# A change to a kernel

A Trainium2 kernel in Tile for eight cores. Each change is traced through the code before it is run; then its result is given, and at the end why.

## The inputs

From the reference program:

~~~python
kernel_name = 'mk_macaron_d1_jaxref_r8_ecfd3b'
~~~

The reference program's inputs, by name, type and shape, before any split over the cores:

~~~text
L0_attn_x: bfloat16 [8, 256, 128]
L0_attn_Wq: bfloat16 [512, 128]
L0_attn_Wk: bfloat16 [512, 128]
L0_attn_Wv: bfloat16 [1024, 128]
L0_attn_Wg: bfloat16 [1024, 128]
L0_attn_Wo: bfloat16 [128, 1024]
L0_attn_gn_weight: bfloat16 [1024]
L0_attn_gn_bias: bfloat16 [1024]
L0_ffn_ln1_g: bfloat16 [128]
L0_ffn_ln1_b: bfloat16 [128]
L0_ffn_w_qkv: bfloat16 [128, 384]
L0_ffn_b_qkv: bfloat16 [384]
L0_ffn_w_o: bfloat16 [128, 128]
L0_ffn_b_o: bfloat16 [128]
L0_ffn_ln2_g: bfloat16 [128]
L0_ffn_ln2_b: bfloat16 [128]
L0_ffn_gate_w: bfloat16 [128, 8]
L0_ffn_gate_b: bfloat16 [8]
L0_ffn_W1: bfloat16 [8, 128, 512]
L0_ffn_b1: bfloat16 [8, 512]
L0_ffn_W2: bfloat16 [8, 512, 128]
L0_ffn_b2: bfloat16 [8, 128]
~~~

## The kernel

This version passes the check below. Parts that the changes do not touch are left out, as marked.

~~~python
from types import SimpleNamespace
import numpy as np
import ml_dtypes
import concourse.bass as bass
import concourse.tile as tile
from concourse import mybir
F32 = mybir.dt.float32
BF = mybir.dt.bfloat16
I32 = mybir.dt.int32
AF = mybir.ActivationFunctionType
ALU = mybir.AluOpType
AX = mybir.AxisListType
# ... lines 13 to 15 left out
CF = 0.25
KB = 1.0 / (128.0 * CF)
# ... lines 18 to 37 left out
def kernel(tc, ins, outs):
    nc = tc.nc
    out = outs[0]
    I = {k.replace("L0_", ""): v for k, v in ins.items()}
    with tc.sbuf_pool(name="w", bufs=1) as W, tc.sbuf_pool(name="act", bufs=1) as P, \
# ... lines 43 to 47 left out
            return PA.tile([128, 1024], dt, tag="A", name=f"pa{cnt[0]}")
        def pb(dt=F32, n=512):
            cnt[0] += 1
            return PB.tile([128, n], dt, tag="B", name=f"pb{cnt[0]}")
# ... lines 52 to 54 left out
        def wt(shape, dt, name):
            return W.tile(shape, dt, name=name)
        with tc.manual_schedule():
            body(nc, tc, I, W, R2, RH, pa, pb, sb, wt)
# ... lines 59 to 62 left out
                    cc.remote_dma_broadcast_einops(every[:, :, a, :], x3[:, 128 * a:128 * a + 128],
                                                   remote_sem=cc.sems[a], repeat="R p f -> S p R f")
                for a in range(2):
                    cc.wait_inc(cc.sems[a], 16, acquire=[every[:, :, a, :]])
        nc.sync.dma_start(out=out[:, :, :].rearrange("r (p a) d -> p r a d", a=2), in_=every[:])
def body(nc, tc, I, W, R2, RH, pa, pb, sb, wt):
    V, S, G, T = nc.vector, nc.scalar, nc.gpsimd, nc.tensor
    with tc.manual_schedule():
        S.preload_act_table_set("natural_log_exp_and_others")
        tab_d = nc.inline_tensor(_tables(), name="tab_d")
        x0 = wt([128, 2, 128], BF, "x0")
        vb = wt([128, 8], BF, "vb")
        vg = wt([8, 2, 128], BF, "vg")
# ... lines 76 to 82 stand in the diff
        gb_bc = wt([128, 8], BF, "gb_bc")
        b2r = wt([8, 128], BF, "b2r")
        nv = wt([128, 8, 128], BF, "nv")
        wqT = wt([128, 2, 2, 512], BF, "wqT")
        wgT = wt([128, 1024], BF, "wgT")
        tab = wt([128, 4, 2, 2, 256], BF, "tab")
        woT = wt([128, 8, 128], BF, "woT")
        def ld(dst, src):
            nc.sync.dma_start(out=dst, in_=src)
        def ldv(c0, name, n=1):
            nc.sync.dma_start(out=vb[:, c0:c0 + n], in_=I[name].rearrange("(c p) -> p c", p=128),
                              allow_slow_non_contiguous=True)
        def ldt(dst, name):
            nc.sync.dma_start_transpose(out=dst, in_=I[name][:, :])
        def ldw1(e, n):
            e = slice(e, e + n)
            nc.sync.dma_start(out=w1[:, e], in_=I["ffn_W1"][e].rearrange("e d f -> d e f"))
# ... lines 100 to 109 stand in the diff
        def ldtab(ot):
            nc.sync.dma_start(out=tab[:, ot].rearrange("p b c t -> p (b c t)"), in_=tab_d[:, 1024 * ot:1024 * ot + 1024])
        ones = wt([128, 128], BF, "ones")
        m16 = wt([128, 16], BF, "m16")
        ident = wt([128, 128], BF, "ident")
        epsc = wt([128, 2], F32, "epsc")
        warm = wt([128, 512], BF, "warm")
        M4 = wt([128, 4, 128], BF, "M4")
        m4 = wt([128, 4], BF, "m4")
        cen = wt([128, 128], BF, "cen")
        identf = wt([128, 128], F32, "identf")
        cmask = wt([128, 128], BF, "cmask")
        sel = wt([128, 8, 128], BF, "sel")
        ebig = wt([128, 8, 128], BF, "ebig")
        v9s = [wt([128, 2, 16, 9], BF, f"v9_{i}") for i in range(2)]
        safes = [wt([128, 2, 128], BF, f"safe{i}") for i in range(2)]
        V.memset(ones[:], 1.0)
        def c_m16():
            G.affine_select(out=m16[:], in_=ones[:, 0:16], pattern=[[-8, 16]], compare_op=ALU.is_ge, fill=0.0, base=0,
                            channel_multiplier=1)
            G.affine_select(out=m16[:], in_=m16[:], pattern=[[8, 16]], compare_op=ALU.is_ge, fill=0.0, base=7,
                            channel_multiplier=-1)
        def c_id():
            G.affine_select(out=ident[:], in_=ones[:], pattern=[[-1, 128]], compare_op=ALU.is_equal, fill=0.0, base=0,
                            channel_multiplier=1)
# ... lines 135 to 140 stand in the diff
            V.tensor_reduce(out=m4[:], in_=m16[:].rearrange("p (g j) -> p j g", j=4), axis=AX.X, op=ALU.max)
            V.tensor_copy(M4[:], m4[:].unsqueeze(2).to_broadcast([128, 4, 128]))
        def heat(n):
            if n:
                wp = pb()
                T.matmul(wp[:], lhsT=warm[:, 0:128], rhs=warm[:], start=True, stop=True)
        vc = wt([128, 7], F32, "vc")
        def col(i):
            return vc[:, i:i + 1]
        def c_vb():
            V.tensor_copy(vc[:, 0:5], vb[:, 0:5])
        def c_v9(n):
            G.memset(v9s[n][:], 1.0)
        def c_idf():
            G.tensor_copy(identf[:], ident[:])
        def c_cen():
            G.tensor_scalar_add(cen[:], ident[:], -1.0 / 128)
        def c_lc():
            G.tensor_copy(vc[:, 5:7], vb[:, 5:7])
            G.tensor_scalar_mul(bkb[:], vb[:, 6:7], KB)
            G.tensor_scalar(LC[:], cen[:], col(5), bkb[:], ALU.mult, ALU.add)
        def c_cb(i):
            c = (4, 6, 7)[i]
            G.tensor_copy(cb_[:, i, :], vb[:, c:c + 1].to_broadcast([128, 128]))
        def c_safe(n):
            G.memset(safes[n][:], 0.0)
        def c_gwg():
            G.tensor_scalar_mul(gwg[:], gw_b[:], col(5))
        def c_ebig():
            G.memset(ebig[:], 0.0)
            G.memset(ebig[:].rearrange("p h c -> p (h c)")[:, 0:1024:129], 1.0 / 128)
        def c_sel():
            G.affine_select(out=sel[:], in_=ones[:].unsqueeze(1).to_broadcast([128, 8, 128]),
                            pattern=[[-1, 8], [0, 128]], compare_op=ALU.is_equal, fill=0.0, base=0,
                            channel_multiplier=1)
        def c_cmask():
            G.affine_select(out=cmask[:], in_=ones[:], pattern=[[1, 128]], compare_op=ALU.is_ge, fill=0.0, base=0,
                            channel_multiplier=-1)
        def copy(eng, dst, src, bias=None):
            if eng is S:
                S.copy(dst, src) if bias is None else S.activation(dst, src, AF.Identity, bias=bias)
            else:
                eng.tensor_copy(dst, src) if bias is None else eng.tensor_scalar_add(dst, src, bias)
        w1a = wt([128, 8, 512], BF, "w1a")
        LC = wt([128, 128], BF, "LC")
        bkb = wt([128, 1], F32, "bkb")
        gwg = wt([128, 8], F32, "gwg")
        bobs = wt([128, 264], F32, "bobs")
        bobc, bob, gbb = bobs[:, 0:128], bobs[:, 128:256], bobs[:, 256:264]
        woc = wt([128, 128], BF, "woc")
        cb_ = wt([128, 3, 128], BF, "colb")
# ... lines 192 to 200 stand in the diff
        def woce(eng):
            copy(eng, woc[:], pp["woc"][:, 0:128])
        def smallm():
            pp["small"] = ps = pb()
            T.matmul(ps[:, 0:128], lhsT=cb_[:, 0, :], rhs=woc[:], start=True, stop=False)
            T.matmul(ps[:, 0:128], lhsT=cb_[:, 2, :], rhs=cen[:], start=False, stop=True)
            T.matmul(ps[:, 128:256], lhsT=cb_[:, 0, :], rhs=wo_f[:], start=True, stop=False)
            T.matmul(ps[:, 128:256], lhsT=cb_[:, 2, :], rhs=ident[:], start=False, stop=True)
            T.matmul(ps[:, 256:264], lhsT=cb_[:, 1, :], rhs=gw_b[:], start=True, stop=False)
            T.matmul(ps[:, 256:264], lhsT=ident[:], rhs=gb_bc[:], start=False, stop=True)
        def smalle(eng):
            copy(eng, bobs[:], pp["small"][:, 0:264])
# ... lines 213 to 216 left out
        def rotw(w, s, eng):
            o = wqT[:, w, 0, :].rearrange("p (b s i) -> p b s i", s=2, i=32)
            r = wqT[:, w, 1, :].rearrange("p (b s i) -> p b s i", s=2, i=32)
            copy(eng, r[:, :, s, :], o[:, :, 1 - s, :])
        def wvm(half):
            pp["wv", half] = ps = pb()
            for h in range(4):
                T.matmul(ps[:, 128 * h:128 * h + 128], lhsT=nv[:, 4 * half + h, :], rhs=cen[:], start=True, stop=True)
        def wve(half, eng):
            copy(eng, wvT[:, 4 * half:4 * half + 4, :].rearrange("p a b -> p (a b)"), pp["wv", half][:])
        def gnm():
            pp["gn"] = ps = pb(BF, 1024)
            for i in range(2):
                T.transpose(ps[:, 8 * i:8 * i + 8], vg[:, i, :], ident[0:8, 0:8])
        def gne(eng):
            copy(eng, gnc[:].rearrange("p a b -> p (a b)"), pp["gn"][:, 0:16])
        def wosc(i, k, eng):
            hs = slice(4 * k, 4 * k + 4)
            dst = (wow, wob)[i]
            eng.tensor_tensor(out=dst[:, hs], in0=woT[:, hs],
                              in1=gnc[:, i, hs].unsqueeze(2).to_broadcast([128, 4, 128]), op=ALU.mult)
# ... lines 238 to 246 left out
        def ffn(xin, n, last):
            q_ = lambda a: slice(128 * a, 128 * a + 128)
# ... lines 249 to 263 left out
            def rl1():
                rstd(r1[:], mv[:, :, 1])
            def hn(a):
                V.tensor_scalar(h[:, a, :], xin[:, a, :], mv[:, a, 0:1], r2[:, a:a + 1], ALU.subtract, ALU.mult)
            def ht(a):
                hp[a] = pb(BF, 1024)
                T.transpose(hp[a][:, 0:128], h[:, a, :], ident[:])
            def hte(a, eng):
                if eng is S:
                    S.activation(hT[:, q_(a)], hp[a][:, 0:128], AF.Identity, bias=col(1), scale=col(0))
                else:
                    V.tensor_scalar(hT[:, q_(a)], hp[a][:, 0:128], col(0), col(1), ALU.mult, ALU.add)
            def mask_q(a, eng):
                eng.tensor_tensor(out=q4[:, a], in0=M4[:], in1=qs[:, q_(a)].unsqueeze(1).to_broadcast([128, 4, 128]),
                                  op=ALU.mult)
            def qm(a):
                qp[a] = pb()
                T.matmul(qp[a][:, 0:128], lhsT=wqkv[:, 0:128], rhs=hT[:, q_(a)], start=True, stop=True)
# ... lines 282 to 286 left out
            def vm(a):
                if a == 0:
                    qp["v"] = pa()
                T.matmul(qp["v"][:, 512 * a:512 * a + 128], lhsT=hT[:, q_(a)], rhs=wqkv[:, 256:384], start=True,
                         stop=True)
            def xpv(a, eng):
                eng.tensor_scalar(xp[:, a, :], xin[:, a, :], mv[:, a, 0:1], r1[:, a:a + 1], ALU.subtract, ALU.mult)
            def qe(a, eng):
                copy(eng, qs[:, q_(a)], qp[a][:, 0:128], col(2))
            def ke(a, eng):
                copy(eng, kT[:, q_(a)], qp["k"][:, 512 * a:512 * a + 128])
            def ve(a, eng):
                copy(eng, v9[:, a, :, 0:8], qp["v"][:, 512 * a:512 * a + 128].rearrange("p (h d) -> p h d", d=8))
            PT = shared["PT"]
            on = sb([128, 2, 128], BF, "on")
# ... lines 302 to 306 left out
            def sc(c):
                a, hg, kt = c // 4, (c // 2) % 2, c % 2
                sps[c] = sp = pa()
                for i in range(2):
                    g = 2 * hg + i
                    ps = slice(32 * g, 32 * g + 32)
                    T.matmul(sp[:, 512 * i:512 * i + 512], lhsT=kT[ps, q_(kt)],
                             rhs=q4[ps, a].rearrange("p h q -> p (h q)"), start=True, stop=True)
# ... lines 315 to 327 left out
            def avn(a, hg):
                v = avs[a][:, 0:144].rearrange("p (h c) -> p h c", c=9)
                hs = slice(8 * hg, 8 * hg + 8)
                rc = sb([128, 8], F32, "rcf")
                V.reciprocal(rc[:], v[:, hs, 8])
                V.tensor_tensor(out=on[:, a, 64 * hg:64 * hg + 64].rearrange("p (h c) -> p h c", c=8),
                                in0=v[:, hs, 0:8], in1=rc[:].unsqueeze(2).to_broadcast([128, 8, 8]), op=ALU.mult)
            def select(a, hs):
                V.copy_predicated(on[:, a, hs], fl[:, 0:1].to_broadcast([128, hs.stop - hs.start]), safe[:, a, hs])
            bd = {}
            def bound1():
                aq = sb([128, 2], F32, "aq")
                V.tensor_reduce(out=aq[:, 0:1], in_=qs[:], axis=AX.X, op=ALU.max, apply_absolute_value=True)
                V.tensor_reduce(out=aq[:, 1:2], in_=kT[:], axis=AX.X, op=ALU.max, apply_absolute_value=True)
                bd["pr"] = sb([128, 128], BF, "pr")
                V.tensor_scalar(bd["pr"][:], ones[:], aq[:, 0:1], aq[:, 1:2], ALU.mult, ALU.mult)
            def bound2m():
                bd["bp"] = bp = pb()
                T.matmul(bp[:, 0:16], lhsT=bd["pr"][:], rhs=m16[:], start=True, stop=True)
# ... lines 347 to 350 left out
            def fallback():
                rv = nc.values_load(fl[0:1, 0:1], min_val=0, max_val=1)
                with tc.If(rv != 0):
                    with tc.For_i(0, 16) as hd:
# ... lines 355 to 357 left out
                        V.tensor_tensor(out=km[:], in0=kT[:], in1=m16[:, bass.ds(hd, 1)].to_broadcast([128, 256]),
                                        op=ALU.mult)
# ... lines 360 to 384 left out
            def o_e(a, eng):
                copy(eng, oT[:, q_(a)], ops[a][:, 0:128])
            def xpc_(a, eng):
                eng.tensor_tensor(out=xpc[:, a, :], in0=xp[:, a, :], in1=bobc, op=ALU.add)
            def bx_(eng):
                eng.tensor_tensor(out=bx[:], in0=xp[:], in1=bob.unsqueeze(1).to_broadcast([128, 2, 128]), op=ALU.add)
                eng.tensor_scalar_mul(bx[:], bx[:], 0.5)
                eng.tensor_tensor(out=bx[:], in0=bx[:], in1=xin[:], op=ALU.add)
# ... lines 393 to 398 left out
            def sq(a, eng):
# ... lines 400 to 402 left out
                else:
                    ys[a] = sb([128, 128], F32, "ys")
                    V.tensor_copy(ys[a][:], yT[a][:, 0:128])
                    V.tensor_tensor(out=sy[a][:], in0=ys[a][:], in1=ys[a][:], op=ALU.mult)
# ... lines 407 to 409 left out
            def rs(a):
                rb[a] = sb([128, 128], F32, "rb")
                rstd(rb[a][:], yT[a][:, 128:256], 1.0 / 128)
            def hfe(a):
                hf[a] = sb([128, 128], F32, "hf")
                V.tensor_tensor(out=hf[a][:], in0=yT[a][:, 0:128], in1=rb[a][:], op=ALU.mult)
            def hbe(a, eng):
                hb[a] = sb([128, 128], BF, "hb")
                copy(eng, hb[a][:], hf[a][:], CF)
# ... lines 419 to 423 left out
            def gate1(a):
                gt[a] = sb([128, 16], F32, "lg")
                V.tensor_tensor(out=gt[a][:, 0:8], in0=lp[a][:, 256:264], in1=gbb, op=ALU.add)
# ... lines 427 to 431 left out
            def gate2(a):
                em = sb([128, 8], F32, "em")
                V.scalar_tensor_tensor(em[:], gt[a][:, 0:8], gt[a][:, 9:10], ge[a][:, 0:8], ALU.is_ge, ALU.mult)
                den = sb([128, 1], F32, "den")
                V.tensor_scalar(den[:], ge[a][:, 9:10], 2.0, 2.0, ALU.mult, ALU.add)
# ... lines 437 to 441 left out
            def base1(a):
                T.transpose(lp[a][0:8, 128:256], ew[a][:], identf[:])
# ... lines 444 to 449 left out
            def base2(a):
                T.matmul(lp[a][:, 0:128], lhsT=oT[:, q_(a)], rhs=wo_f[:], start=True, stop=False)
                T.matmul(lp[a][:, 0:128], lhsT=ewT[a][:], rhs=b2r[:], start=False, stop=True)
            def base2e(a):
                V.scalar_tensor_tensor(acc[:, a, :], lp[a][:, 0:128], 0.5, bx[:, a, :], ALU.mult, ALU.add)
            up, hid, dn, wh = {}, {}, {}, {}
# ... lines 456 to 459 left out
            def ewbe(u):
                wh[u] = sb([128, 2, 128], BF, "wh")
                V.scalar_tensor_tensor(wh[u][:], wh["p", u][:, 0:256].rearrange("p (e q) -> p e q", e=2), 0.5,
                                       hb[1][:].unsqueeze(1).to_broadcast([128, 2, 128]), ALU.mult, ALU.mult)
            def up_(a, u):
                up[a, u] = p = pa()
                for i in range(2):
                    rhs = wh[u][:, i, :] if a == 1 and u >= 2 else hb[a][:]
                    for j in range(4):
                        T.matmul(p[:, 512 * i + 128 * j:512 * i + 128 * j + 128],
                                 lhsT=w1a[:, 2 * u + i, :].rearrange("p (c j) -> p j c", j=4)[:, j, :], rhs=rhs,
                                 start=True, stop=True)
# ... lines 472 to 480 stand in the diff
                joined = a == 1 and u >= 2
                first = joined and "j" not in dn
                if not joined or first:
                    dn[a, u] = pb()
                    if first:
                        dn["j"] = dn[a, u]
                p = dn["j"] if joined else dn[a, u]
                for i in range(2):
                    for j in range(4):
                        end = j == 3 and (i == 1 and not first)
                        T.matmul(p[:, 0:128] if joined else p[:, q_(i)], lhsT=hid[a, u][:, i, 128 * j:128 * j + 128],
                                 rhs=w2[:, 2 * u + i, j, :], start=(first and i == 0 and j == 0) if joined else j == 0,
                                 stop=end if joined else j == 3)
            res = acc if not last else wt([128, 256], BF, "mine")
            def comb(a, e):
                dst = acc[:, a, :]
                if last and e == 7:
                    dst = res[:, q_(a)]
                V.scalar_tensor_tensor(dst, dn[a, e // 2][:, q_(e % 2)], ew[a][:, e:e + 1], acc[:, a, :], ALU.mult,
                                       ALU.add)
            def fin():
                V.tensor_tensor(out=res[:, q_(1)] if last else acc[:, 1, :], in0=dn["j"][:, 0:128], in1=acc[:, 1, :],
                                op=ALU.add)
            return SimpleNamespace(**locals())
        def retention(x1):
# ... lines 506 to 514 left out
            og = sb([128, 8, 256], BF, "og")
# ... lines 516 to 522 left out
            def hn(a):
                V.tensor_scalar(h[:, a, :], x1[:, a, :], mv[:, a, 0:1], rr[:, a:a + 1], ALU.subtract, ALU.mult)
            def ht(a):
                hp[a] = pb(BF, 1024)
                T.transpose(hp[a][:, 0:128], h[:, a, :], ident[:])
            def hte(a, eng):
                copy(eng, hT[:, a:256:2], hp[a][:, 0:128])
            tmps, rps, sps = {}, {}, {}
            def rotm(ot, w):
                rps[ot, w] = ps = pb()
                for c in range(2):
                    T.matmul(ps[:, 256 * c:256 * c + 256], lhsT=wqT[:, w, c, 128 * ot:128 * ot + 128], rhs=hT[:],
                             start=True, stop=True)
            def rotv(ot, w):
                if ot not in tmps:
                    tmps[ot] = sb([128, 2, 2, 256], BF, "rtmp")
                V.tensor_tensor(out=tmps[ot][:, w], in0=rps[ot, w][:].rearrange("p (c t) -> p c t", c=2),
                                in1=tab[:, ot, w], op=ALU.mult)
            def rota(ot, w, eng):
                eng.tensor_tensor(out=qk[:, ot, w], in0=tmps[ot][:, w, 0, :], in1=tmps[ot][:, w, 1, :], op=ALU.add)
            gps, vps = {}, {}
            def gm(i):
                gps[i] = ps = pb()
                for k in range(2):
                    T.matmul(ps[:, 256 * k:256 * k + 256], lhsT=wgT[:, 256 * i + 128 * k:256 * i + 128 * k + 128],
                             rhs=hT[:], start=True, stop=True)
            def ge(i):
                S.activation(sg[:, 2 * i:2 * i + 2, :].rearrange("p a t -> p (a t)"), gps[i][:], AF.Silu)
            def vm(c, a):
                vps[c, a] = ps = pb()
                T.matmul(ps[:], lhsT=hT[:, 128 * a:128 * a + 128],
                         rhs=wvT[:, 4 * c:4 * c + 4, :].rearrange("p a b -> p (a b)"), start=True, stop=True)
            def ve(c, a, eng):
                copy(eng, vt[:, a, 4 * c:4 * c + 4, :].rearrange("p a b -> p (a b)"), vps[c, a][:])
            def score(ot):
                ps = pa()
                for i in range(2):
                    rs_ = slice(64 * i, 64 * i + 64)
                    T.matmul(ps[:, 512 * i:512 * i + 256], lhsT=qk[rs_, ot, 1, 0:128], rhs=qk[rs_, ot, 0, :],
                             start=True, stop=True)
                for i in range(2):
                    rs_ = slice(64 * i, 64 * i + 64)
                    T.matmul(ps[:, 512 * i + 256:512 * i + 384], lhsT=qk[rs_, ot, 1, 128:256],
                             rhs=qk[rs_, ot, 0, 128:256], start=True, stop=True)
                sps[ot] = ps[:].rearrange("p (h b t) -> p h b t", h=2, b=4)
            def mask(ot, eng):
                dst = ST[:, 2 * ot:2 * ot + 2, 0:3:2, :]
                if eng is V:
                    V.tensor_tensor(out=dst, in0=sps[ot][:, :, 0:3:2, :],
                                    in1=cmask[:].unsqueeze(1).unsqueeze(1).to_broadcast([128, 2, 2, 128]), op=ALU.mult)
                else:
                    S.copy(dst, sps[ot][:, :, 0:3:2, :])
                    for i in range(2):
                        G.affine_select(out=ST[:, 2 * ot + i, 0:3:2, :], in_=ST[:, 2 * ot + i, 0:3:2, :],
                                        pattern=[[0, 2], [1, 128]], compare_op=ALU.is_ge, fill=0.0, base=0,
                                        channel_multiplier=-1)
            def offd(ot, eng):
                copy(eng, ST[:, 2 * ot:2 * ot + 2, 1, :], sps[ot][:, :, 1, :])
            ops = {}
            def outp(ot):
                ps = pb()
                for i in range(2):
                    hd = 2 * ot + i
                    T.matmul(ps[:, 256 * i:256 * i + 256], lhsT=vt[:, 0, hd, :],
                             rhs=ST[:, hd, 0:2, :].rearrange("p a t -> p (a t)"), start=True, stop=True)
                    T.matmul(ps[:, 256 * i + 128:256 * i + 256], lhsT=vt[:, 1, hd, :], rhs=ST[:, hd, 2, :],
                             start=False, stop=True, skip_group_check=True)
                ops[ot] = ps
            def square(ot):
                ps = ops[ot]
                S.activation(sqo[:, 2 * ot:2 * ot + 2, :].rearrange("p a t -> p (a t)"), ps[:], AF.Square)
            def ogm(ot):
                ps = ops[ot]
                V.tensor_tensor(out=og[:, 2 * ot:2 * ot + 2, :].rearrange("p a t -> p (a t)"), in0=ps[:],
                                in1=sg[:, 2 * ot:2 * ot + 2, :].rearrange("p a t -> p (a t)"), op=ALU.mult)
            pvs, r8s, prs = {}, {}, {}
            def var(half, k):
                if k == 0:
                    pvs[half] = pb()
                for hd in (4 * half + 2 * k, 4 * half + 2 * k + 1):
                    T.matmul(pvs[half][:, 0:256], lhsT=ebig[:, hd, :], rhs=sqo[:, hd, :], start=(hd == 4 * half),
                             stop=(hd == 4 * half + 3))
            def rnorm(half):
                lv = sb([128, 256], F32, "lv")
                S.activation(lv[:], pvs[half][:, 0:256], AF.Ln, bias=epsc[:, 0:1])
                r8s[half] = r8 = sb([128, 256], BF, "r8")
                S.activation(r8[:], lv[:], AF.Exp, scale=-0.5)
            def bcast(half):
                prs[half] = pr = pa()
                for k in range(4):
                    T.matmul(pr[:, 256 * k:256 * k + 256], lhsT=sel[:, 4 * half + k, :], rhs=r8s[half][:], start=True,
# ... lines 614 to 623 stand in the diff
                if fst:
                    yp[a] = pb()
                srcs, wts = (sg, wob) if bias else (u, wow)
                for hd in (2 * q, 2 * q + 1):
                    T.matmul(yp[a][:, 0:128], lhsT=srcs[:, hd, a:256:2], rhs=wts[:, hd, :], start=fst,
                             stop=not bias and hd == 7)
                    fst = False
            def fin(a):
                V.tensor_add(x2[:, a, :], yp[a][:, 0:128], x1[:, a, :])
            return SimpleNamespace(**locals())
        A = ffn(x0, 0, False)
        R = retention(A.acc)
        B = ffn(R.x2, 1, True)
        body.x3 = B.res
        c_warm()
# ... lines 639 to 644 stand in the diff
        A.st(1)
# ... lines 646 to 695 stand in the diff
        c_vb()
        A.hte(0, V)
        A.hte(1, V)
        A.km(0)
        A.km(1)
        A.qm(0)
        A.qm(1)
        heat(1)
# ... lines 704 to 724 stand in the diff
        A.sc(2)
# ... lines 726 to 744 stand in the diff
        A.bound2e()
        smalle(V)
# ... lines 747 to 773 stand in the diff
        w1m(4)
        A.avn(1, 0)
        A.hfe(0)
        A.select(1, slice(0, 64))
# ... lines 778 to 816 stand in the diff
        A.dn_(0, 0)
        A.base2e(0)
        A.hbe(1, V)
        A.gate1(1)
        A.act(0, 3, 0)
        A.act(0, 2, 0)
        A.gexp(1)
        A.dn_(0, 3)
        A.up_(1, 0)
        A.act(1, 0, 0)
        A.comb(0, 0)
        A.comb(0, 1)
        A.comb(0, 2)
# ... lines 830 to 888 stand in the diff
        R.hte(1, S)
        heat(1)
        S.preload_act_table_set("silu_and_others")
        wve(0, S)
        R.hte(0, V)
        R.rotm(0, 1)
        R.rotv(0, 1)
        R.rotm(1, 1)
        R.rotm(0, 0)
        R.gm(2)
        R.ge(2)
        R.rotv(0, 0)
        R.rota(0, 0, G)
        R.rota(0, 1, V)
# ... lines 903 to 910 stand in the diff
        R.ve(0, 0, S)
        R.rotv(1, 1)
# ... lines 913 to 918 stand in the diff
        R.ge(3)
        R.ve(0, 1, S)
        R.rotv(2, 0)
        R.mask(0, V)
        R.rota(2, 0, V)
        R.offd(0, V)
        R.rotv(2, 1)
        R.score(1)
        R.offd(1, S)
# ... lines 928 to 959 stand in the diff
        R.square(2)
# ... lines 961 to 991 stand in the diff
        B.rl2(0)
        B.st(1)
# ... lines 994 to 1010 stand in the diff
        B.ve(1, S)
        B.qe(1, S)
        B.ve(0, S)
# ... lines 1014 to 1023 stand in the diff
        B.bound2e()
        B.sc(2)
        B.ex(2)
        B.sc(3)
        B.av(0, 0)
        B.ex(3)
        B.sc(4)
        B.avn(0, 0)
        B.av(0, 1)
        B.fallback()
        B.xpv(0, G)
        B.xpc_(0, V)
        B.avn(0, 1)
        B.select(0, slice(0, 128))
        B.ex(4)
        B.sc(6)
        B.sc(5)
        B.ex(6)
        B.ex(5)
        B.o_T(0)
        B.y_0(0)
        B.o_e(0, V)
        B.y_T(0)
        B.sq(0, S)
# ... lines 1048 to 1057 stand in the diff
        B.up_(0, 0)
        B.gate1(0)
        B.act(0, 0, 0)
        B.gexp(0)
        B.av(1, 1)
# ... lines 1063 to 1134 stand in the diff
~~~

## The check

Each version is built for the chip and then run in the instruction-level simulator with its race detector on. The run must end, and the outputs must be finite and agree with the reference within bounds. A version can fail by a data race, a semaphore race, a deadlock, NaN or inf, wrong values, a read of memory that it has not written, or a refusal by the build. The simulator fills memory that was never written with NaN and refuses most reads of bytes that still belong to an earlier tile. Tile gives a tile its slot at its first write; tiles of one tag take their slots in the order in which the code first writes them, while other ready work may be reordered; a deadlock over slots is found when the kernel is built. The race detector takes semaphore waits and drains, with what follows from them, as order. Queue order serves between TensorE's matmuls and transposes, except in the row-tile case below; on another engine it does not order a compute instruction's write after an earlier compute instruction's read, whatever the distance. It also counts as data races, when nothing orders them, two engines on one PSUM bank and 32-partition quadrant, reads included; two matmuls from different row tiles of one tiling mode into one bank and quadrant; and two Pool instructions in which different Q7 cores both read or both write the same 16 partitions, the cores being counted from each operand's start partition. A wait on an engine's compute instruction covers its earlier compute instructions. Most reads of SBUF or PSUM bytes last written under another tensor's name are refused, padding included.

## Change 1, to the kernel above

~~~diff
--- before.py
+++ after.py
@@ -76,7 +76,7 @@
         wqkv = wt([128, 384], BF, "wqkv")
         w1 = wt([128, 8, 512], BF, "w1")
         w2 = wt([128, 8, 4, 128], BF, "w2")
-        b1b = wt([128, 8, 512], BF, "b1b")
+        b1r = wt([1, 8, 512], BF, "b1r")
         woTf = wt([128, 128], BF, "woTf")
         wo_f = wt([128, 128], BF, "wo_f")
         gw_b = wt([128, 8], BF, "gw_b")
@@ -100,10 +100,8 @@
         def ldw2(e, n):
             e = slice(e, e + n)
             nc.sync.dma_start(out=w2[:, e], in_=I["ffn_W2"][e].rearrange("e (p j) d -> p e j d", j=4))
-        def ldb1(e, n):
-            nc.sync.dma_start(out=b1b[:, e:e + n, :].rearrange("p e f -> p (e f)"),
-                              in_=I["ffn_b1"][e:e + n].rearrange("e f -> (e f)").rearrange("(o n) -> o n", o=1)
-                              .to_broadcast([128, 512 * n]))
+        def ldb1():
+            nc.sync.dma_start(out=b1r[:], in_=I["ffn_b1"].rearrange("(o e) f -> o e f", o=1))
         def ldgb():
             nc.sync.dma_start(out=gb_bc[:],
                               in_=I["ffn_gate_b"].rearrange("(o d) -> o d", o=1).to_broadcast([128, 8]))
@@ -135,6 +133,9 @@
         def c_eps():
             V.memset(epsc[:, 0:1], EPS)
             V.memset(epsc[:, 1:2], EPS * EPS)
+        kbr = wt([1, 128], BF, "kbr")
+        def c_kb():
+            G.memset(kbr[:], KB)
         def c_warm():
             V.memset(warm[:], 0.0)
         def c_M4():
@@ -192,9 +193,10 @@
         pp = {}
         def w1m(e):
             pp["w1", e] = ps = pb()
-            T.matmul(ps[:], lhsT=LC[:], rhs=w1[:, e, :], start=True, stop=True)
-        def w1e(e):
-            V.scalar_tensor_tensor(w1a[:, e, :], b1b[:, e, :], KB, pp["w1", e][:], ALU.mult, ALU.add)
+            T.matmul(ps[:], lhsT=LC[:], rhs=w1[:, e, :], start=True, stop=False)
+            T.matmul(ps[:], lhsT=kbr[:], rhs=b1r[:, e, :], start=False, stop=True)
+        def w1e(e, eng):
+            copy(eng, w1a[:, e, :], pp["w1", e][:])
         def wocm():
             pp["woc"] = ps = pb()
             T.matmul(ps[:, 0:128], lhsT=woTf[:], rhs=cen[:], start=True, stop=True)
@@ -472,9 +474,11 @@
                 hid[a, u] = RH.tile([128, 2, 512], BF, name="hid")
             def act(a, u, split):
                 hflat = hid[a, u][:].rearrange("p e f -> p (e f)")
-                if split:
+                if split == 1:
                     S.activation(hid[a, u][:, 0, :], up[a, u][:, 0:512], AF.Relu)
                     V.tensor_scalar_max(hid[a, u][:, 1, :], up[a, u][:, 512:1024], 0.0)
+                elif split == 2:
+                    V.tensor_scalar_max(hflat, up[a, u][:], 0.0)
                 else:
                     S.activation(hflat, up[a, u][:], AF.Relu)
             def dn_(a, u):
@@ -614,10 +618,14 @@
                              stop=True)
             def unorm(half, k):
                 pr = prs[half]
-                hs = slice(4 * half + 2 * k, 4 * half + 2 * k + 2)
-                V.tensor_tensor(out=u[:, hs, :].rearrange("p a t -> p (a t)"),
-                                in0=og[:, hs, :].rearrange("p a t -> p (a t)"),
-                                in1=pr[:, 512 * k:512 * k + 512], op=ALU.mult)
+                if half == 0:
+                    hs = slice(2 * k, 2 * k + 2)
+                    V.tensor_tensor(out=u[:, hs, :].rearrange("p a t -> p (a t)"),
+                                    in0=og[:, hs, :].rearrange("p a t -> p (a t)"),
+                                    in1=pr[:, 512 * k:512 * k + 512], op=ALU.mult)
+                else:
+                    V.tensor_tensor(out=u[:, 4:8, k:256:2], in0=og[:, 4:8, k:256:2],
+                                    in1=pr[:].rearrange("p (h t) -> p h t", t=256)[:, :, k:256:2], op=ALU.mult)
             yp = [None, None]
             def proj(a, bias, q):
                 fst = yp[a] is None
@@ -639,6 +647,9 @@
         heat(1)
         heat(0)
         c_m16()
+        c_M4()
+        heat(0)
+        heat(1)
         c_v9(0)
         heat(0)
         ld(x0[:], I["attn_x"][0].rearrange("(p a) d -> p a d", a=2))
@@ -646,50 +657,43 @@
         c_eps()
         A.rl2(1)
         heat(1)
-        heat(1)
         A.st(0)
-        c_M4()
         c_id()
-        c_cen()
         A.rl2(0)
-        heat(0)
         heat(0)
         ldv(5, "ffn_ln2_g")
         ldv(7, "ffn_b_o")
+        ldv(2, "ffn_b_qkv", 3)
         ldv(1, "ffn_ln1_b")
         ldv(0, "ffn_ln1_g")
-        ldv(2, "ffn_b_qkv", 3)
-        c_cb(0)
         ld(wqkv[:], I["ffn_w_qkv"][:, :])
         ldw1(0, 4)
+        ldgb()
         ldv(6, "ffn_ln2_b")
         ldt(wqT[:, 0, 0, :], "attn_Wq")
-        ldb1(0, 4)
-        ld(gw_b[:], I["ffn_gate_w"][:, :])
-        ldgb()
+        ldb1()
         ldw1(4, 2)
         ld(wo_f[:], I["ffn_w_o"][:, :])
         ldt(woTf[:], "ffn_w_o")
+        ld(gw_b[:], I["ffn_gate_w"][:, :])
         ldw2(0, 4)
         ldw1(6, 2)
+        ldtab(1)
         ld(nv[:], I["attn_Wv"].rearrange("(a p) i -> p a i", p=128))
-        ldtab(1)
+        ldt(wgT[:], "attn_Wg")
+        ld(b2r[:], I["ffn_b2"][:, :])
+        ld(vg[:, 0, :], I["attn_gn_weight"].rearrange("(a b) -> a b", b=128))
+        ldtab(2)
         ld(vg[:, 1, :], I["attn_gn_bias"].rearrange("(a b) -> a b", b=128))
-        ldt(wgT[:], "attn_Wg")
-        ldb1(4, 2)
-        ld(b2r[:], I["ffn_b2"][:, :])
         ldt(wqT[:, 1, 0, :], "attn_Wk")
         ldtab(0)
         ldw2(4, 4)
-        ldb1(6, 2)
-        ldtab(2)
-        ld(vg[:, 0, :], I["attn_gn_weight"].rearrange("(a b) -> a b", b=128))
         ldt(woT[:], "attn_Wo")
+        c_cen()
         c_cb(2)
         c_lc()
         A.hn(0)
         A.ht(0)
-        A.rl1()
         A.hn(1)
         A.ht(1)
         heat(1)
@@ -704,21 +708,24 @@
         A.vm(0)
         A.vm(1)
         A.ke(1, S)
+        A.rl1()
         A.ke(0, S)
         A.ve(0, S)
         A.ve(1, S)
-        A.xpv(1, V)
         A.qe(0, V)
         A.mask_q(0, V)
         A.qe(1, V)
+        A.bound1()
+        A.xpv(1, V)
         c_cb(1)
+        c_cb(0)
+        A.mask_q(1, G)
         c_safe(0)
-        A.mask_q(1, G)
-        A.bound1()
         heat(1)
         A.sc(0)
         A.ex(0)
         A.sc(1)
+        c_kb()
         w1m(0)
         w1m(1)
         A.ex(1)
@@ -726,19 +733,19 @@
         heat(1)
         A.ex(2)
         A.bound2m()
-        w1e(0)
-        w1e(1)
+        w1e(0, V)
+        w1e(1, V)
         A.sc(3)
         wocm()
         woce(S)
         A.ex(3)
-        heat(1)
         A.av(0, 0)
         heat(1)
         A.xpv(0, V)
         A.avn(0, 0)
         smallm()
         A.sc(4)
+        heat(1)
         A.ex(4)
         A.sc(5)
         A.av(0, 1)
@@ -747,27 +754,27 @@
         c_idf()
         A.fallback()
         ldtab(3)
-        heat(1)
         A.sc(6)
+        heat(1)
         A.ex(5)
-        A.avn(0, 1)
         A.xpc_(0, G)
         c_v9(1)
+        A.xpc_(1, G)
         c_gwg()
-        A.xpc_(1, G)
         A.bx_(G)
+        A.avn(0, 1)
         A.select(0, slice(0, 128))
+        A.sc(7)
         heat(1)
         A.o_T(0)
         A.o_e(0, V)
-        A.sc(7)
         A.y_0(0)
         A.y_T(0)
         A.sq(0, V)
         w1m(3)
         A.av(1, 0)
         A.sumsq(0)
-        w1e(3)
+        w1e(3, V)
         A.ex(6)
         A.ex(7)
         A.rs(0)
@@ -778,39 +785,38 @@
         A.hbe(0, V)
         A.y_0(1)
         A.av(1, 1)
-        heat(1)
         w1m(2)
-        w1e(4)
+        A.avn(1, 1)
+        w1e(4, V)
         A.up_(0, 0)
+        heat(1)
         A.gate_mm(0)
-        heat(0)
-        A.avn(1, 1)
         A.select(1, slice(64, 128))
-        w1e(2)
+        w1e(2, V)
         A.o_T(1)
         w1m(5)
         A.o_e(1, V)
         A.gate1(0)
+        A.up_(0, 1)
+        A.act(0, 1, 0)
         A.gexp(0)
         A.act(0, 0, 0)
         A.y_T(1)
-        A.up_(0, 1)
-        A.act(0, 1, 0)
-        w1e(5)
+        w1e(5, V)
         A.sq(1, V)
         w1m(6)
+        w1m(7)
+        w1e(6, V)
+        w1e(7, V)
+        A.up_(0, 3)
         A.sumsq(1)
-        w1m(7)
         A.up_(0, 2)
         A.rs(1)
         A.dn_(0, 1)
-        w1e(6)
         c_sel()
         A.gate2(0)
         A.base1(0)
         A.base1e(0, S)
-        w1e(7)
-        A.up_(0, 3)
         A.base2(0)
         A.hfe(1)
         A.gate_mm(1)
@@ -830,59 +836,58 @@
         A.comb(0, 3)
         A.dn_(0, 2)
         A.up_(1, 1)
-        gnm()
         A.act(1, 1, 0)
-        gne(S)
         A.gate2(1)
         A.comb(0, 4)
         A.base1(1)
+        gnm()
+        gne(S)
         A.base1e(1, S)
         A.ewbm(2)
         A.ewbe(2)
+        A.base2(1)
         A.ewbm(3)
+        A.comb(0, 5)
         A.ewbe(3)
         A.up_(1, 2)
         A.dn_(1, 0)
-        A.base2(1)
         A.up_(1, 3)
         A.act(1, 2, 0)
         A.dn_(1, 1)
         heat(1)
         wvm(0)
-        A.comb(0, 5)
         A.comb(0, 6)
         A.comb(0, 7)
         R.st(0)
         A.base2e(1)
+        A.comb(1, 0)
         wosc(1, 1, G)
         rotw(1, 1, G)
         c_cmask()
         rotw(0, 0, G)
         c_safe(1)
         wosc(1, 0, G)
-        wosc(0, 0, G)
         c_ebig()
         wosc(0, 1, G)
-        A.comb(1, 0)
-        rotw(0, 1, V)
-        A.act(1, 3, 0)
-        A.dn_(1, 2)
         A.comb(1, 1)
         A.comb(1, 2)
+        A.comb(1, 3)
+        A.act(1, 3, 0)
         R.ln(0)
-        A.comb(1, 3)
         R.hn(0)
+        A.dn_(1, 2)
+        A.dn_(1, 3)
         wvm(1)
-        A.dn_(1, 3)
         R.ht(0)
         A.fin()
+        rotw(0, 1, V)
         R.st(1)
         heat(1)
         R.ln(1)
         wve(1, V)
         R.hn(1)
         rotw(1, 0, G)
-        heat(1)
+        heat(0)
         heat(0)
         R.ht(1)
         heat(1)
@@ -903,8 +908,8 @@
         R.gm(0)
         R.ge(0)
         R.rotm(1, 0)
+        R.gm(1)
         R.rotm(2, 0)
-        R.gm(1)
         R.ge(1)
         R.vm(0, 0)
         R.score(0)
@@ -913,6 +918,7 @@
         R.rotv(1, 0)
         R.rota(1, 1, G)
         R.rota(1, 0, G)
+        wosc(0, 0, G)
         R.gm(3)
         R.vm(0, 1)
         R.rotm(2, 1)
@@ -928,32 +934,32 @@
         S.preload_act_table_set("natural_log_exp_and_others")
         R.rota(2, 1, G)
         R.rotm(3, 1)
+        R.rotm(3, 0)
+        R.vm(1, 0)
         R.outp(0)
         R.vm(1, 1)
-        R.vm(1, 0)
-        R.rotm(3, 0)
         R.ve(1, 0, S)
         R.rotv(3, 1)
         R.mask(1, V)
         R.rotv(3, 0)
         R.rota(3, 0, G)
         R.score(2)
+        R.mask(2, V)
         R.offd(2, V)
         R.square(0)
         R.ve(1, 1, S)
         R.outp(1)
-        R.mask(2, V)
         R.ogm(0)
         R.var(0, 0)
-        R.outp(2)
         R.square(1)
         R.var(0, 1)
         R.rnorm(0)
-        R.rota(3, 1, V)
+        R.rota(3, 1, G)
         R.score(3)
         R.mask(3, V)
         R.ogm(1)
         R.proj(0, 1, 0)
+        R.outp(2)
         R.proj(0, 1, 1)
         R.bcast(0)
         R.offd(3, S)
@@ -961,31 +967,31 @@
         R.outp(3)
         R.square(3)
         R.var(1, 0)
+        R.var(1, 1)
+        R.rnorm(1)
         R.proj(0, 1, 2)
-        R.var(1, 1)
-        R.proj(0, 1, 3)
-        R.rnorm(1)
         R.unorm(0, 0)
         R.ogm(3)
+        R.ogm(2)
         R.unorm(0, 1)
-        R.ogm(2)
+        R.proj(0, 1, 3)
+        R.proj(1, 1, 0)
+        R.proj(1, 1, 1)
         R.proj(0, 0, 0)
-        R.proj(1, 1, 0)
+        R.proj(1, 1, 2)
         R.bcast(1)
+        R.proj(1, 1, 3)
         R.unorm(1, 0)
-        R.proj(1, 1, 1)
-        R.proj(1, 1, 2)
-        R.proj(1, 1, 3)
-        R.unorm(1, 1)
         R.proj(0, 0, 1)
         R.proj(1, 0, 0)
+        heat(1)
         R.proj(1, 0, 1)
+        R.unorm(1, 1)
+        R.proj(0, 0, 2)
         R.proj(1, 0, 2)
-        heat(1)
-        R.proj(0, 0, 2)
         R.proj(0, 0, 3)
+        R.fin(0)
         R.proj(1, 0, 3)
-        R.fin(0)
         R.fin(1)
         heat(1)
         B.st(0)
@@ -994,17 +1000,17 @@
         B.rl2(1)
         B.rl1()
         B.hn(0)
+        B.hn(1)
+        B.ht(1)
         B.ht(0)
-        B.hn(1)
         B.hte(0, V)
-        B.ht(1)
         B.hte(1, V)
+        B.qm(0)
         B.km(0)
-        B.qm(0)
+        B.vm(0)
+        B.vm(1)
         B.km(1)
-        B.vm(0)
-        heat(0)
-        B.vm(1)
+        heat(1)
         B.qm(1)
         B.ke(1, S)
         B.ke(0, S)
@@ -1014,10 +1020,10 @@
         B.mask_q(1, G)
         B.qe(0, V)
         B.mask_q(0, V)
+        heat(1)
         B.sc(0)
         B.ex(0)
         B.sc(1)
-        heat(1)
         B.ex(1)
         B.bound1()
         B.bound2m()
@@ -1048,10 +1054,10 @@
         B.sumsq(0)
         B.rs(0)
         B.av(1, 0)
-        B.xpv(1, V)
         B.avn(1, 0)
         B.hfe(0)
         B.hbe(0, V)
+        B.xpv(1, V)
         B.sc(7)
         B.ex(7)
         B.gate_mm(0)
@@ -1063,72 +1069,73 @@
         B.up_(0, 1)
         B.act(0, 1, 0)
         B.xpc_(1, G)
+        B.avn(1, 1)
+        B.select(1, slice(64, 128))
         B.select(1, slice(0, 64))
         B.bx_(G)
         B.y_0(1)
-        B.avn(1, 1)
-        B.select(1, slice(64, 128))
         B.o_T(1)
         B.up_(0, 2)
         B.o_e(1, V)
         B.gate2(0)
         B.y_T(1)
         B.dn_(0, 0)
-        B.act(0, 2, 0)
         B.sq(1, V)
         B.sumsq(1)
+        B.rs(1)
+        B.act(0, 2, 0)
         B.base1(0)
         B.base1e(0, V)
-        B.rs(1)
         B.hfe(1)
-        B.hbe(1, V)
+        B.hbe(1, G)
         B.up_(0, 3)
         B.base2(0)
         B.gate_mm(1)
         B.dn_(0, 1)
         B.act(0, 3, 0)
-        B.up_(1, 0)
-        B.act(1, 0, 0)
         B.base2e(0)
         B.comb(0, 0)
+        B.comb(0, 1)
+        B.comb(0, 2)
         B.gate1(1)
         B.gexp(1)
-        B.comb(0, 1)
-        B.comb(0, 2)
         B.comb(0, 3)
         B.gate2(1)
         B.dn_(0, 2)
         B.dn_(0, 3)
         B.up_(1, 1)
+        B.base1(1)
+        B.up_(1, 0)
         B.act(1, 1, 0)
-        B.base1(1)
+        B.act(1, 0, 0)
         B.comb(0, 4)
+        B.comb(0, 5)
         B.base1e(1, V)
         B.ewbm(2)
         B.ewbe(2)
         B.ewbm(3)
         B.ewbe(3)
+        B.up_(1, 2)
         B.up_(1, 3)
         B.act(1, 3, 0)
-        B.comb(0, 5)
-        B.dn_(1, 0)
         B.base2(1)
         B.comb(0, 6)
         B.base2e(1)
-        B.up_(1, 2)
+        B.dn_(1, 0)
         B.act(1, 2, 0)
         B.dn_(1, 1)
         B.dn_(1, 3)
         B.dn_(1, 2)
+        heat(1)
+        heat(1)
+        heat(0)
+        B.comb(0, 7)
         B.comb(1, 0)
-        heat(1)
-        heat(1)
-        heat(1)
         B.comb(1, 1)
-        B.comb(0, 7)
         B.comb(1, 2)
         B.comb(1, 3)
+        heat(1)
+        heat(1)
+        heat(0)
+        heat(0)
         B.fin()
-        heat(1)
-        heat(0)
-        heat(1)
~~~

### Trace

1. Hunks in order.
- `b1b` [128,8,512] becomes `b1r` [1,8,512], and one `ldb1()` replaces three broadcast loads.
- `kbr` [1,128] bf16 and `c_kb` (Pool memset) are new.
- `w1m` gains a K=1 matmul into its `pb()` bank, and `w1e` becomes a copy on a chosen engine.
- `act` gains `split == 2`.
- `unorm` for half 1 splits by token parity instead of by head.
- Prologue: `c_M4`, `c_cen`, `c_cb(0)`, loads, `rl1` and `bound1` move.
- FFN A: `sc(7)`, `avn`, `w1m/w1e(6,7)`, `up_`, `gnm/gne`, `base2(1)` and combs move.
- Retention: `rota(3,1)` goes to Pool; `outp(2)`, `var`, `proj`, `unorm` and `wosc(0,0)` move.
- FFN B: `hbe(1)` goes to Pool; `act`, `up_`, `dn_`, combs and heats move.

2. New bias path. Is the value the same? `KB` = 1/(128·0.25) = 1/32, exact in bf16. `lhsT=kbr[:]` is [1,128] and `rhs=b1r[:, e, :]` is [1,512], so the product is KB·b1[e] on all 128 output rows. The old `b1b*KB + ps` gave the same sum. The first matmul has `start=True, stop=False`, the second `start=False, stop=True`, over the same 512 fp32 columns, so every has_written bit is set when the second adds. The Trainium skill's PSUM page states this accumulate rule. `w1e(e, V)` is then a PSUM-to-SBUF copy, legal on VectorE.

3. Who writes `b1r` and `kbr` before the read? `ldb1()` stands in the load block, long before `w1m(0)`, and covers e=0..7. `c_kb()` stands directly before `w1m(0)` and fills all 128 elements. The source view is [1,8,512], the same as the destination. Tile derives both waits. `kbr` sits on partition 0, so Pool core 0 owns it, and every other Pool operand here also starts at partition 0.

4. Could the K=1 matmul count as another row tile in the same bank and quadrant? The first has K=128 (full array), the second K=1 at row 0, so these are not two row tiles of one tiling mode. `base2` has the same shape, K=128 `oT` followed by the rows of `b2r` (8). A bank reaches its next tile after its readers. No race follows.

5. Are the `w1a` slices ready for `up_`? `up_(0,0)` reads e=0,1, and both `w1e` precede it. `up_(0,1)` reads e=2,3: `w1e(3)` is early and `w1e(2)` stands before `o_T(1)`. `up_(0,3)` reads e=6,7, whose copies stand directly before it. `up_(0,2)` reads e=4,5, both done. `split == 2` has no printed caller.

6. `unorm` half 1. `u[:, 4:8, k:256:2]` is [128,4,128]; `pr` viewed as `h=4, t=256` and sliced with k=0 or 1 is also [128,4,128]. `pr` was filled as 256·k for heads 4..7, so head h−4 matches. `proj(a,0,q)` reads `u[:, hd, a:256:2]`, so parity k equals a. `unorm(1,0)` precedes `proj(0,0,2)` and `proj(0,0,3)`; `unorm(1,1)` precedes `proj(1,0,2)` and `proj(1,0,3)`. `proj(0,0,1)` and `proj(1,0,0..1)` read heads 0..3, written by both half-0 `unorm`s. `ogm(3)` and `ogm(2)` precede half 1. No unwritten read.

7. Accumulation flags of `proj`. For a=0 the order is bias 0,1,2,3 and then u 0,1,2,3; the start falls in (0,1,0) and the stop in (0,0,3), before `fin(0)`. For a=1 it is the same, with `fin(1)` after (1,0,3). `yp` tiles are whole `pb()` tiles, so neither start clears the other's bits.

8. Retention producers. `outp(2)` now stands after `proj(0,1,0)`, still before `square(2)`; `mask(2)`, `offd(2)`, `ve(1,0)` and `ve(1,1)` precede it. `var(1,1)` follows `square(3)`, and `rnorm(1)` follows `var(1,1)`. `rota(3,1,G)` reads `rtmp` in SBUF, is legal on Pool and precedes `score(3)`. `wosc(0,0,G)` precedes every non-bias `proj`.

9. Slot deadlock: the pool sizes are left out. Is there a PE first write that waits on a reader which itself needs a later PE instruction? Four one-bank slots and two two-bank slots would fill the eight banks; this is used as a trial assumption only.
- A tail: at `gnm`, `lp[1]`, `dn[0,2]`, `dn[0,3]` and `gn` are held. `gne(S)` follows only `act(1,1,0)`, whose `up_` is earlier, so `ewbm(2)` gets a slot. For `ewbm(3)`, `ewbe(2)` and `comb(0,5)` both stand ahead of `ewbe(3)` on VectorE.
- `wvm(0)` is held until `wve(0, S)`, past `R.ht(1)`. Beside it stand, among others, the joined `dn` tile (freed by `A.fin()`), `wv1` (freed by `wve(1, V)`) and `hp[0]`, `hp[1]`; heats have no reader.
- Retention: at `var(1,0)`, `yp[0]`, ops 2, ops 3 and `pvs[1]` are held. `proj(1,1,0)` needs one release; `rnorm(1)`, `ogm(3)` and `ogm(2)` depend only on earlier PE work.

10. FFN B slots. At `dn_(0,1)`, `lp[0]`, `dn[0,0]` and `lp[1]` are held; `hfe(1)`, which frees `yT[1]` ahead of `gate_mm(1)`, and `base2e(0)` need only earlier PE work. At the end `dn[0,3]`, `dn[1,0]`, `dn[1,1]` and `j` fill four slots and a heat follows. The combs and `fin` that free them stand later in text but on VectorE, and need nothing after the heat. No cycle.

11. Two-bank and `hid` slots. In A, `act(0,1)` and `act(0,0)` free the slots for `up_(0,3)` and `up_(0,2)`; `gexp(0)` between them needs `gate1(0)`, already fed. In B, `up_(0,3)` can use the slot freed by `act(0,1)` although `act(0,2)` moved later. `act(1,3)` may wait for `dn_(1,1)` or `dn_(1,0)`, but neither waits for it on PE. `joined` opens with `dn_(1,2)` in A and `dn_(1,3)` in B; the second call closes the sum, and `fin` follows both.

12. Remaining moves.
- `rl1` precedes the first `xpv`.
- `bound1` follows both `qe` and both `ke`.
- `c_cen` precedes `c_lc`; `c_cb(0)` and the `gw_b` and `gb_bc` loads precede `smallm`.
- `base2e(1)` precedes `comb(1,0)`, and all a=0 combs precede `R.st(0)`.
- In B, `xpv(1,V)` precedes `xpc_(1,G)` and `bx_(G)`; both `select(1,...)` follow `avn(1,1)`.
- `hbe(1, G)` reads SBUF `hf[1]`, so Pool never touches PSUM.

13. Space: `b1r` reserves the same 8 KiB per partition as `b1b`, since fewer partitions still take the bytes on all 128. `kbr` adds 256 bytes, perhaps padded. The growth is small.

14. Weighing. No certain fault appears. The riskiest new access is the parity-split `unorm(1,1)`, placed after `proj(1,0,1)`; it closes because `proj(0,0,2)` reads only even tokens and `proj(1,0,2)` comes later. The remaining doubt is slot counts in lines left out. The forecast is that the version passes.

Verdict before the run: it passes the check (chance of passing: 88 in 100).

### Result

The version passed the check.

## Why change 1 passed

A near version read memory that it had not written, or went out of bounds:

~~~text
concourse.bass_interp.WorkerFailure: Worker process crashed during simulation: 1 (exit code 1), 2 (exit code 1), 3 (exit code 1), 4 (exit code 1), 5 (exit code 1), 6 (exit code 1), 7 (exit code 1), 8 (exit code 1)
Worker 1 raised RuntimeError: Attempt to read data for sbuf tensor u_27_190 (id: 78) accessed memory that's uninitialized
(The other workers' errors are in this exception's `raised`, and on stderr.)
~~~

From that version to this one:

~~~diff
--- before.py
+++ after.py
@@ -986,8 +986,8 @@
         R.proj(1, 0, 0)
         heat(1)
+        R.proj(1, 0, 1)
+        R.unorm(1, 1)
         R.proj(0, 0, 2)
-        R.proj(1, 0, 1)
         R.proj(1, 0, 2)
-        R.unorm(1, 1)
         R.proj(0, 0, 3)
         R.fin(0)
~~~

The place where it could most easily have broken is `u` in retention. `R.unorm(1, k)` no longer writes two heads for all tokens. It writes heads 4 to 7 for one token parity, `u[:, 4:8, k:256:2]`. `proj(a, 0, q)` reads heads 2q and 2q+1 at `a:256:2`, so `R.proj(1, 0, 2)` reads heads 4 and 5 at the odd tokens, which only `R.unorm(1, 1)` writes.

Here `R.unorm(1, 1)` stands before `R.proj(1, 0, 2)`. `R.proj(0, 0, 2)` and `R.proj(0, 0, 3)` read even tokens, written by the earlier `R.unorm(1, 0)`. `R.proj(1, 0, 1)` reads heads 2 and 3, written by `R.unorm(0, 1)`.

The near version put `R.unorm(1, 1)` after `R.proj(1, 0, 2)`. Its message names tensor `u_27_190` as read uninitialized. It names no instruction, but `R.proj(1, 0, 2)` is the only read of `u` that the shown hunk leaves ahead of its writer, and nothing else differs from the version that passed, so it is the one.

The rule comes from the check and the message: memory must be written before it is read. Tile builds dependencies from the accesses it has seen, so a write coded later gives the earlier read nothing to wait for. The near version was not run on a chip.

The trace in hindsight. Step 6 decided it: it matched parity k to `a` and placed `unorm(1,1)` ahead of `proj(1,0,2)`, which is exactly the order the near version lacks. Step 14 named the same access as the riskiest. Steps 9, 10 and part of 11 rested on left-out lines: the pool sizes, the `RH` depth and the bodies that create `lp` and `yT`; step 9 marks its slot counts as a trial assumption. The pass settles for this build that no slot deadlock arises and that space suffices, and it settles for the simulator the row-tile question of step 4.

To carry over. When a producer is re-split along another axis, here from heads to token parity, and calls are reordered too, list for each consumer the exact heads and tokens it reads and check that the call writing them stands earlier in the code.
